# A change to a kernel

A Trainium2 kernel in raw Bass. Each change is traced through the code before it is run; then its result is given, and at the end why.

## The inputs

From the reference program:

~~~python
kernel_name = 'mk_gnn_resnorm_d1_gnn_r64_adf00f'
_drawn_inputs = setup_inputs
def setup_inputs(seed: int=0):
    np.random.seed(seed)
    _w = jnp.asarray
    def _rec_inputs():
        import jax
        import jax.numpy as jnp
        _gk = jax.random.key(seed)
        x = -0.0001006 + 1 * jax.random.normal(jax.random.fold_in(_gk, 1), (100000, 96), jnp.float32)
        src = jax.random.randint(jax.random.fold_in(_gk, 2), (50000,), 0, 100000, jnp.int32)
        dst = jnp.minimum((100000 * jax.random.uniform(jax.random.fold_in(_gk, 3), (50000,)) ** 2.0).astype(jnp.int32), 99999)
        _o = jnp.argsort(dst, stable=True)
        src = src[_o]
        dst = dst[_o]
        edge_attr_32 = 0.000196303 + 1.00016 * jax.random.normal(jax.random.fold_in(_gk, 11), (50000, 32), jnp.float32)
        return (x, src, dst, edge_attr_32)
    x, src, dst, edge_attr_32 = _rec_inputs()
    def _L0_gnn_setup():
        import jax, jax.numpy as jnp
        import numpy as np
        N, E = (50000, 12500)
        DIN = DOUT = 96
        DE = 32
        def _egnn_conv(x, src, dst, edge_attr, W_msg, W_edge, W_root, b):
            msg = x[src] @ W_msg + edge_attr @ W_edge
            agg = jax.ops.segment_max(msg, dst, num_segments=x.shape[0])
            agg = jnp.where(jnp.isneginf(agg), 0.0, agg)
            return agg + x @ W_root + b
        key = jax.random.key(seed)
        ks = jax.random.split(key, 10)
        rn = lambda k, sh, sc: jax.random.normal(k, sh, jnp.float32) * sc
        return {'X': rn(ks[0], (N, DIN), 1.0), 'edge_index': jax.random.randint(ks[1], (2, E), 0, N, jnp.int32), 'edge_attr': rn(ks[2], (E, DE), 1.0), 'W1_msg': rn(ks[3], (DIN, DOUT), DIN ** (-0.5)), 'W1_edge': rn(ks[4], (DE, DOUT), DE ** (-0.5)), 'W1_root': rn(ks[5], (DIN, DOUT), DIN ** (-0.5)), 'b1': jnp.zeros((DOUT,), jnp.float32), 'W2_msg': rn(ks[6], (DOUT, DOUT), DOUT ** (-0.5)), 'W2_edge': rn(ks[7], (DE, DOUT), DE ** (-0.5)), 'W2_root': rn(ks[8], (DOUT, DOUT), DOUT ** (-0.5)), 'b2': jnp.zeros((DOUT,), jnp.float32)}
    _L0_gnn_all = _L0_gnn_setup()
    _L0_gnn_in = {k: v for k, v in _L0_gnn_all.items() if k in ('W1_msg', 'W1_edge', 'W1_root', 'b1', 'W2_msg', 'W2_edge', 'W2_root', 'b2')}
    del _L0_gnn_all
    return {'x': x, 'src': src, 'dst': dst, 'edge_attr_32': edge_attr_32, 'L0_gnn_W1_msg': _L0_gnn_in['W1_msg'], 'L0_gnn_W1_edge': _L0_gnn_in['W1_edge'], 'L0_gnn_W1_root': _L0_gnn_in['W1_root'], 'L0_gnn_b1': _L0_gnn_in['b1'], 'L0_gnn_W2_msg': _L0_gnn_in['W2_msg'], 'L0_gnn_W2_edge': _L0_gnn_in['W2_edge'], 'L0_gnn_W2_root': _L0_gnn_in['W2_root'], 'L0_gnn_b2': _L0_gnn_in['b2']}
def setup_inputs(seed=0):
    import zlib
    import numpy as np
    out = dict(_drawn_inputs(seed))
    spreads = {'L0_gnn_b1': (0.0, 0.1), 'L0_gnn_b2': (0.0, 0.1)}
    factors = {}
    for name, (base, spread) in spreads.items():
        noise = np.random.default_rng([zlib.crc32(name.encode()), seed]).standard_normal(out[name].shape)
        drawn = base * np.exp(spread * noise) if base else spread * noise
        out[name] = jnp.asarray(drawn.astype(out[name].dtype))
    for name, factor in factors.items():
        out[name] = (out[name] * factor).astype(out[name].dtype)
    return out
~~~

## The kernel

This version passes the check below. Parts that the changes do not touch are left out, as marked.

~~~python
from contextlib import ExitStack
import concourse.bass as bass
from concourse import mybir
F32 = mybir.dt.float32
BF16 = mybir.dt.bfloat16
I32 = mybir.dt.int32
ALU = mybir.AluOpType
ACT = mybir.ActivationFunctionType
AX_X = mybir.AxisListType.X
P = 128
GROUP = 4
RI = 16
SB = P * RI
SPARE = 2 * SB
SLOPE = 0.01
EPS = 1e-5
BIG = 3.3895313892515355e38
DMA = 16
LAST = 6
META_STEPS = 21
NORM_STEPS = 3
BACK_STEP = 1
SCAN = GROUP * P
def gnn(nc, x, src, dst, edge_attr, weights, out):
    N, D = x.shape
    E, DE = edge_attr.shape
    K = D + DE
    NSB, E_LEFT = divmod(E, SB)
    NBL, N_LEFT = divmod(N, SB)
    EJ = 8
    EP, NP = E_LEFT // EJ, N_LEFT // RI
    assert K == P and EP * EJ == E_LEFT and NP * RI == N_LEFT and EP <= P and NP <= P
    assert NSB % 2 == 0 and NBL == 2 * NSB and NBL % LAST == 0
    HALF = RI // 2
    NG = RI // GROUP
    EG_LEFT = EJ // GROUP
    SB_USES = (NSB // 2 + 1, NSB // 2)
    EDGE_GROUPS = NSB * NG + EG_LEFT
    BLOCKS = NBL + 1
    MP = 125
    MC = E // MP
    assert MP * MC == E
    with ExitStack() as ctx:
        def sb(name, shape, dt):
            return ctx.enter_context(nc.sbuf_tensor(name, shape, dt))
        def psum(name, shape):
            return ctx.enter_context(nc.psum_tensor(name, shape, F32))
        def sem(name):
            return ctx.enter_context(nc.semaphore(name))
        def sems(name, n=2):
            return [sem(f"{name}{i}") for i in range(n)]
        root = [nc.dram_tensor(f"root{i}", (N + SPARE, D), F32, kind="Internal").ap() for i in range(2)]
        rows_to_dram = nc.dram_tensor("scatter_rows", (E,), I32, kind="Internal").ap()
        keep_dram = nc.dram_tensor("keep_row", (E,), BF16, kind="Internal").ap()
        needs_dram = nc.dram_tensor("needs_table", (BLOCKS, 2), I32, kind="Internal").ap()
# ... lines 56 to 64 left out
        src_now = sb("src_now", [P, 2, RI], I32)
        rows_now = sb("rows_now", [P, 2, RI], I32)
        stats = sb("stats", [P, RI, 6], F32)
        small = sb("small", [P, 2, 6, RI], F32)
        slopes = sb("slopes", [P, 1], F32)
        eps = sb("eps", [P, 1], F32)
        first = sb("first", [P, NSB + 1], I32)
        below = sb("below", [P, 2, NSB + 1], F32)
        share = sb("share", [P, 2, NSB + 1], F32)
        bound_i = sb("bound_i", [P, 1], I32)
        bound = sb("bound", [P, 1], F32)
        needs = sb("needs", [P, 2], I32)
        needs_f = sb("needs_f", [P, 2], F32)
        gathered = [shared[:, i * RI * K:(i + 1) * RI * K].rearrange("p (r k) -> p r k", k=K) for i in range(2)]
# ... lines 79 to 90 left out
        def meta(i, dt):
            a = flat[0:MP, meta_at - (i + 1) * MC:meta_at - i * MC]
            return a if dt is F32 else a.bitcast(dt)
        this_dst, next_dst, prev_dst, number = (meta(i, I32) for i in range(4))
# ... lines 95 to 105 left out
        preset, dst_in, meta_step, meta_out = sem("preset"), sem("dst_in"), sem("meta_step"), sem("meta_out")
        numbered, spare_zeroed = sem("numbered"), sem("spare_zeroed")
# ... lines 108 to 111 left out
        src_staged, rows_in, edges_turned = sems("src_staged"), sems("rows_in"), sems("edges_turned")
        attr_in, attr_placed = sem("attr_in"), sem("attr_placed")
        et_full, et_free, et_scaled = sems("et_full", NG - 1), sems("et_free"), sems("et_scaled")
        em_full, em_free = sem("em_full"), sem("em_free")
        keep_in, scan_part, scanned = sem("keep_in"), sem("scan_part"), sem("scanned")
        eb_full, eb_free = sem("eb_full"), sem("eb_free")
        pool_open = sem("pool_open")
        rows_staged = sems("rows_staged")
        staged, scattered = sems("staged"), [sems("scattered_a"), sems("scattered_b")]
        last_in, leaky_done = sems("last_in", 3), sem("leaky_done")
        y_full, y_free = sems("y_full", NG), [sems("y_free_a", NG), sems("y_free_b", NG)]
        vec_step, var_done, dev_done = sem("vec_step"), sem("var_done"), sem("dev_done")
        inverted, scaled = sem("inverted"), sem("scaled")
        out_stored = sems("out_stored")
        def blocks(a, width):
            return a[0:NBL * SB, :].rearrange("(b p r) d -> b p (r d)", p=P, r=width)
        def rows_left(a):
            return a[NBL * SB:N, :].rearrange("(p r) d -> p (r d)", r=RI)
# ... lines 130 to 138 left out
        dst_row = dst.rearrange("(a e) -> a e", a=1)
        LAYER_ROWS = ((NSB // 2 * RI + EJ) * DMA, NSB // 2 * RI * DMA)
        class Slot:
            def __init__(self, layer, it, odd):
                self.layer, self.odd, self.full = layer, odd, it is not None
                self.s = 2 * it + odd if self.full else NSB
                self.half = it if self.full else NSB // 2
                self.use = layer * SB_USES[odd] + self.half
                self.order = layer * (NSB + 1) + self.s
                self.ep, self.ej = (P, RI) if self.full else (EP, EJ)
                self.egroups = NG if self.full else EG_LEFT
                self.cols = self.ep * self.ej
                self.np = P if self.full else NP
                self.nblocks = 2 if self.full else 1
                self.ngroups = NG * self.nblocks
            def block(self, k):
                return 2 * self.s + k
            def block_use(self, k):
                return self.layer * (NSB + (1 if k == 0 else 0)) + self.s
            def ngroup_use(self, j):
                return self.layer * BLOCKS * (NG // 2) + self.block(j // NG) * (NG // 2) + (j % NG) // 2
            def root_use(self, j):
                return self.layer * BLOCKS + self.block(j // NG)
            def egroup_use(self, q):
                return self.layer * (EDGE_GROUPS // 2) + self.s * (NG // 2) + q // 2
            def egroup(self, q):
                return self.layer * EDGE_GROUPS + self.s * NG + q
            def rows(self):
                return self.layer * LAYER_ROWS[self.odd] + (self.half * RI + self.ej) * DMA
            def nodes_turned(self, j):
                if j % NG == NG - 1:
                    return block_turned[j // NG], self.block_use(j // NG) + 1
                return nt_full[j % NG], self.root_use(j) + 1
            def edges_turned(self, q):
                if q == self.egroups - 1:
                    return edges_turned[self.odd], self.use + 1
                return et_full[q], (self.order if q == 0 else self.layer * NSB + self.s) + 1
            def stages(self):
                if self.layer:
                    return SB_USES[self.odd] + (self.half + 1) * DMA
                return self.half + 1
            def scan_parts(self):
                return self.layer * (NSB * (NG - 1) + EG_LEFT - 1) + self.s * (NG - 1)
        def slots(body, eng, layer):
            for odd in range(2):
                body(Slot(layer, 0, odd))
            with eng.Fori(1, NSB // 2) as it:
                for odd in range(2):
                    body(Slot(layer, it, odd))
            body(Slot(layer, None, 0))
        def staggered(body, eng, layer):
            body(None, Slot(layer, 0, 0), None)
            body(Slot(layer, 0, 0), Slot(layer, 0, 1), None)
            body(Slot(layer, 0, 1), Slot(layer, 1, 0), Slot(layer, 0, 0))
            with eng.Fori(1, NSB // 2 - 1) as it:
                body(Slot(layer, it, 0), Slot(layer, it, 1), Slot(layer, it - 1, 1))
                body(Slot(layer, it, 1), Slot(layer, it + 1, 0), Slot(layer, it, 0))
            end = NSB // 2 - 1
            body(Slot(layer, end, 0), Slot(layer, end, 1), Slot(layer, end - 1, 1))
            body(Slot(layer, end, 1), Slot(layer, None, 0), Slot(layer, end, 0))
            body(Slot(layer, None, 0), None, Slot(layer, end, 1))
            body(None, None, Slot(layer, None, 0))
        def counts(t, n, back):
            groups = t.egroups if t else 0, n.ngroups if n else 0, back.egroups if back else 0
            return *groups, max(groups[0] + 1, groups[1] + 1, (BACK_STEP if t else 0) + groups[2])
        def stage(eng, t, copy):
            if isinstance(t.s, int) and t.s == 0:
                eng.wait_ge(block_turned[0], (t.layer + 1) * (NSB + 1))
                eng.wait_ge(block_turned[1], (t.layer + 1) * NSB)
            eng.wait_ge(eb_free, t.egroup(t.egroups))
            eng.wait_ge(scattered[t.layer][t.odd], t.half * RI * DMA)
            tiles = bass.ds(t.s * RI, t.ej)
            to, of = nodes_in[0:t.ep, t.odd, 0:t.ej * D], hold[0:t.ep, tiles, :].rearrange("p r d -> p (r d)")
            copy(to, of).then_inc(staged[t.odd], DMA if t.layer else 1)
        def root_to_sbuf(eng, t, j):
            bank, half = j % 2, (j % NG) // 2
            eng.wait_ge(no_full[bank], t.ngroup_use(j) + 1)
            if j % 2 == 0:
                eng.wait_ge(root_stored[half], DMA * t.root_use(j))
            at = slice((j % 2) * GROUP * D, (j % 2 + 1) * GROUP * D)
            to, of = root_out[0:t.np, half, at], no_ps[bank][0:t.np, 0:GROUP * D]
            return lambda copy: copy(to, of).then_inc(no_free[bank], 1)
        class Last:
            def __init__(self, it, k):
                it, k = it + k // LAST, k % LAST
                self.b = LAST * it + k
                self.use2, self.use3 = it * (LAST // 2) + k // 2, it * (LAST // 3) + k // 3
                self.k2, self.k3 = k % 2, k % 3
                self.full = not (isinstance(self.b, int) and self.b == NBL)
                self.n = P if self.full else NP
                self.there = not (isinstance(self.b, int) and self.b >= BLOCKS)
        def last_phase(eng, body):
            for k in range(LAST):
                body(0, k)
            with eng.Fori(1, NBL // LAST - 1) as it:
                for k in range(LAST):
                    body(it, k)
            for k in range(LAST + 1):
                body(NBL // LAST - 1, k)
        block = ctx.enter_context(nc.Block())
        @block.sync
        def _(sp):
            sp.dma_start(src_all[:, 0:NSB * RI].rearrange("p (s r) -> p s r", r=RI), src_full).then_inc(src_in, DMA)
            sp.wait_ge(preset, 1)
            sp.dma_start(src_all[0:EP, NSB * RI:NSB * RI + EJ], src_left).then_inc(src_in, DMA)
            for layer in range(2):
                w_msg, w_e, w_r, bias = weights[4 * layer:4 * layer + 4]
# ... lines 246 to 248 left out
                sp.dma_start(w_root[D:D + 1, layer, :], bias.rearrange("(a d) -> a d", a=1)).then_inc(weights_in, DMA)
            sp.dma_start(this_dst, dst.rearrange("(p c) -> p c", c=MC)).then_inc(dst_in, DMA)
            sp.wait_ge(preset, 3)
            last = (MP - 1) * MC
            sp.dma_start(next_dst[0:MP - 1, :], dst[1:last + 1].rearrange("(p c) -> p c", c=MC)).then_inc(dst_in, DMA)
            sp.dma_start(next_dst[MP - 1:MP, 0:MC - 1], dst_row[:, last + 1:E]).then_inc(dst_in, DMA)
            sp.dma_start(prev_dst[0:1, 1:MC], dst_row[:, 0:MC - 1]).then_inc(dst_in, DMA)
            sp.dma_start(prev_dst[1:MP, :], dst[MC - 1:E - 1].rearrange("(p c) -> p c", c=MC)).then_inc(dst_in, DMA)
            with nc.allow_non_contiguous_dma(reason="the first dst of each superblock"):
                sp.dma_start(first[0:BLOCKS, :], dst_row[:, 0:E:SB].to_broadcast([BLOCKS, NSB + 1])).then_inc(dst_in, DMA)
            sp.wait_ge(zeroed, 1)
            for layer in range(2):
                for i in range(SPARE // SB):
                    to = root[layer][N + i * SB:N + (i + 1) * SB, :].rearrange("(p r) d -> p (r d)", r=RI)
                    sp.dma_start(to, zero_rows).then_inc(spare_zeroed, DMA)
            sp.wait_ge(meta_step, META_STEPS)
            sp.dma_start(rows_to_dram.rearrange("(p c) -> p c", c=MC), target).then_inc(meta_out, DMA)
            sp.dma_start(keep_dram.rearrange("(p c) -> p c", c=MC), keep_all).then_inc(meta_out, DMA)
            sp.dma_start(needs_dram, needs[0:BLOCKS, :]).then_inc(meta_out, DMA)
            def loads(t):
                h = h_of[t.layer]
                for k in range(t.nblocks):
# ... lines 271 to 275 left out
                    if k == 0:
                        sp.wait_ge(attr_placed, t.order)
                        if t.full:
                            sp.dma_start(attr[:], attr_full[t.s]).then_inc(attr_in, DMA)
                        else:
                            sp.dma_start(attr[0:EP, 0:EJ * DE], attr_left).then_inc(attr_in, DMA)
            def load_rows(t):
                if t.layer:
                    stage(sp, t, sp.dma_start)
                sp.wait_ge(scattered[t.layer][t.odd], t.half * RI * DMA)
                if t.full:
                    sp.dma_start(rows_now[:, t.odd, :], to_full[t.s]).then_inc(rows_staged[t.odd], DMA)
                else:
                    sp.dma_start(rows_now[0:EP, t.odd, 0:EJ], to_left).then_inc(rows_staged[t.odd], DMA)
            for layer in range(2):
                slots(loads, sp, layer)
                slots(load_rows, sp, layer)
                if layer == 0:
                    for odd in range(2):
                        sp.wait_ge(scattered[0][odd], LAYER_ROWS[odd])
        @block.gpsimd
        def _(pool):
            nc.gpsimd.memset(ident[:], 0.0).then_inc(numbered, 1)
            pool.wait_ge(numbered, 1)
            nc.gpsimd.affine_select(out=ident[:], in_=ident[:], compare_op=ALU.not_equal, fill=1.0, base=0,
                                    pattern=[[-1, P]], channel_multiplier=1).then_inc(ident_done, 1)
            nc.gpsimd.iota(number, pattern=[[1, MC]], base=0, channel_multiplier=MC).then_inc(numbered, 1)
            nc.gpsimd.iota(bound_i[:], pattern=[[0, 1]], base=SB, channel_multiplier=SB).then_inc(numbered, 1)
            def gather(t):
                pool.wait_ge(src_staged[t.odd], t.layer * SB_USES[0] + t.half + 1)
                pool.wait_ge(edges_turned[t.odd], t.use)
                pool.sem_inc(pool_open, 1)
                for i in range(t.ej):
                    nc.gpsimd.indirect_dma_start(
                        out=gathered[t.odd][0:t.ep, i, 0:D], out_offset=None, in_=h_of[t.layer],
                        in_offset=bass.IndirectOffsetOnAxis(ap=src_now[0:t.ep, t.odd, i:i + 1], axis=0),
                    ).then_inc(rows_in[t.odd], DMA)
            def scatter(t):
                pool.wait_ge(staged[t.odd], t.stages())
                pool.wait_ge(rows_staged[t.odd], DMA * (t.use + 1))
                pool.sem_inc(pool_open, 1)
                for i in range(t.ej):
                    nc.gpsimd.indirect_dma_start(
                        out=root[t.layer],
                        out_offset=bass.IndirectOffsetOnAxis(ap=rows_now[0:t.ep, t.odd, i:i + 1], axis=0),
                        in_=nodes_in[0:t.ep, t.odd, i * D:(i + 1) * D], in_offset=None, compute_op=ALU.add,
                    ).then_inc(scattered[t.layer][t.odd], DMA)
            for layer in range(2):
                slots(gather, pool, layer)
                pool.wait_ge(spare_zeroed, 2 * (SPARE // SB) * DMA)
                for half in range(2):
                    pool.wait_ge(root_stored[half], (layer + 1) * BLOCKS * DMA)
                slots(scatter, pool, layer)
                for odd in range(2):
                    pool.wait_ge(scattered[layer][odd], LAYER_ROWS[odd])
        @block.tensor
        def _(pe):
            pe.wait_ge(ident_done, 1)
            pe.wait_ge(weights_in, 8 * DMA)
            pe.wait_ge(zeroed, 2)
            def turn_nodes(t, j):
                k, g, bank = j // NG, j % NG, j % 2
                if g == 0:
                    pe.wait_ge(block_in[k], DMA * (t.block_use(k) + 1))
                pe.wait_ge(nt_free[bank], t.ngroup_use(j))
                for i in range(GROUP):
                    at = (g * GROUP + i) * D
                    last = nc.tensor.transpose(nt_ps[bank][0:D, i * t.np:(i + 1) * t.np],
                                               nodes_in[0:t.np, k, at:at + D], ident[0:t.np, 0:t.np])
                last.then_inc(t.nodes_turned(j)[0], 1)
            def root_of(t, j):
                bank = j % 2
                pe.wait_ge(nt_free[bank], t.ngroup_use(j) + 1)
                pe.wait_ge(no_free[bank], t.ngroup_use(j))
                for i in range(GROUP):
                    last = nc.tensor.matmul(no_ps[bank][0:t.np, i * D:(i + 1) * D],
                                            nodes_t[0:D + 1, bank, i * t.np:(i + 1) * t.np],
                                            w_root[0:D + 1, t.layer, :], start=True, stop=True)
                last.then_inc(no_full[bank], 1)
            def turn_edges(t, q):
                bank = q % 2
                if q == 0:
                    pe.wait_ge(rows_in[t.odd], t.rows())
                    pe.wait_ge(attr_placed, t.order + 1)
                pe.wait_ge(et_free[bank], t.egroup_use(q))
                for i in range(GROUP):
                    last = nc.tensor.transpose(et_ps[bank][:, i * t.ep:(i + 1) * t.ep],
                                               gathered[t.odd][0:t.ep, q * GROUP + i, :], ident[0:t.ep, 0:t.ep])
                last.then_inc(t.edges_turned(q)[0], 1)
            def messages(t, q):
                bank = q % 2
                pe.wait_ge(et_free[bank], t.egroup_use(q) + 1)
                pe.wait_ge(em_free, t.egroup(q))
                ins = nc.tensor.matmul(em_ps[0:D, 0:GROUP * t.ep], w_edge[:, t.layer, :],
                                       edges_t[:, 0:GROUP * t.ep], start=True, stop=True)
                ins.then_inc(em_full, 1)
            def turn_back(t, q):
                pe.wait_ge(scanned, t.order + 1)
                pe.wait_ge(eb_free, t.egroup(q))
                for i in range(GROUP):
                    cols = msgs[t.odd][0:D, q * GROUP + i:t.cols:t.ej]
                    last = nc.tensor.transpose(eb_ps[0:t.ep, i * D:(i + 1) * D], cols, ident[0:D, 0:D])
                last.then_inc(eb_full, 1)
            def slot(t, n, back):
                egroups, ngroups, bgroups, steps = counts(t, n, back)
# ... lines 381 to 391 left out
                        turn_back(back, j - first_back)
            for layer in range(2):
                staggered(slot, pe, layer)
            pe.wait_ge(eb_free, 2 * EDGE_GROUPS)
            def add(it, k):
                t = Last(it, k)
                pe.wait_ge(leaky_done, t.b + 1)
                for g in range(NG):
                    pe.wait_ge(y_free[t.k2][g], t.use2)
                    cols = slice(g * GROUP * D, (g + 1) * GROUP * D)
                    y = y_ps[t.k2][g][0:t.n, 0:GROUP * D]
                    nc.tensor.matmul(y, ident[0:t.n, 0:t.n], last_x[t.k3][0:t.n, cols], start=True, stop=False)
                    nc.tensor.matmul(y, ident[0:t.n, 0:t.n], last_root[t.k3][0:t.n, cols], start=False,
                                     stop=True).then_inc(y_full[g], 1)
            last_phase(pe, add)
        @block.scalar
        def _(act):
            act.wait_ge(meta_out, 3 * DMA)
            def read_nodes(t, j):
                bank = j % 2
                act.wait_ge(*t.nodes_turned(j))
                act.wait_ge(no_full[bank], t.ngroup_use(j))
                cols = slice(0, GROUP * t.np)
                nc.scalar.activation(nodes_t[0:D, bank, cols], nt_ps[bank][0:D, cols], ACT.Copy,
                                     scale=SLOPE if t.layer else 1.0,
                                     ).then_inc((nt_scaled if t.layer else nt_free)[bank], 1)
            def read_edges(t, q):
                bank = q % 2
                act.wait_ge(*t.edges_turned(q))
                act.wait_ge(em_full, t.egroup(q))
                cols = slice(0, GROUP * t.ep)
                nc.scalar.activation(edges_t[:, cols], et_ps[bank][:, cols], ACT.Copy,
                                     scale=slopes[:, 0:1] if t.layer else 1.0,
                                     ).then_inc((et_scaled if t.layer else et_free)[bank], 1)
            def read_messages(t, q):
                act.wait_ge(em_full, t.egroup(q) + 1)
                if q == 0:
                    act.wait_ge(scanned, t.order)
                    view = keep_full[t.s] if t.full else keep_left
                    act.dma_start(keep[0:D, 0:t.cols], view.to_broadcast([D, t.cols])).then_inc(keep_in, DMA)
                to = msgs[t.odd][0:D, 0:t.cols].rearrange("d (p r) -> d p r", r=t.ej)[:, :, q * GROUP:(q + 1) * GROUP]
                nc.scalar.activation(to, em_ps[0:D, 0:GROUP * t.ep].rearrange("d (i p) -> d p i", i=GROUP),
                                     ACT.Copy).then_inc(em_free, 1)
            def read_root(t, j):
                root_to_sbuf(act, t, j)(nc.scalar.copy)
            def store_root(t, j):
                half = (j % NG) // 2
                act.wait_ge(no_free[0], t.ngroup_use(j - 1) + 1)
                act.wait_ge(no_free[1], t.ngroup_use(j) + 1)
                view = root[t.layer]
                at = slice(half * HALF * D, (half + 1) * HALF * D)
                if t.full:
                    to = blocks(view, RI)[t.block(j // NG)][:, at]
                else:
                    to = rows_left(view)[:, at]
                act.dma_start(to, root_out[0:t.np, half, :]).then_inc(root_stored[half], DMA)
            def slot(t, n, back):
                egroups, ngroups, bgroups, steps = counts(t, n, back)
# ... lines 450 to 460 left out
                            store_root(n, j - 2)
                    if t and j == 1:
                        store_root(t, t.ngroups - 1)
            for layer in range(2):
                staggered(slot, act, layer)
                if layer == 0:
                    slots(lambda t: stage(act, t, nc.scalar.copy), act, layer)
            act.wait_ge(eb_full, 2 * EDGE_GROUPS)
            def load(t, before=None):
                need = [act.value_load(needs_dram[bass.ds(t.b, 1), odd:odd + 1], min_val=1, max_val=LAYER_ROWS[odd])
                        for odd in range(2)]
                if before:
                    act.wait_ge(y_full[NG - 1], before.b + 1)
                for odd in range(2):
                    act.wait_ge(scattered[1][odd], need[odd])
                x_at = blocks(x, RI)[t.b] if t.full else rows_left(x)
                root_at = blocks(root[1], RI)[t.b] if t.full else rows_left(root[1])
                act.dma_start(last_root[t.k3][0:t.n, :], root_at).then_inc(last_in[t.k3], DMA)
                act.dma_start(last_x[t.k3][0:t.n, :], x_at).then_inc(last_in[t.k3], DMA)
            def deviation(t):
                act.wait_ge(var_done, t.b + 1)
                nc.scalar.activation(small[0:t.n, t.k2, 3, :], small[0:t.n, t.k2, 2, :], ACT.Sqrt,
                                     bias=eps[0:t.n, 0:1]).then_inc(dev_done, 1)
            def normalise(t, g):
                for i in range(GROUP):
                    r = g * GROUP + i
                    last = nc.scalar.activation(
                        last_out[t.k2][0:t.n, r * D:(r + 1) * D], y_ps[t.k2][g][0:t.n, i * D:(i + 1) * D],
                        ACT.Identity, bias=small[0:t.n, t.k2, 5, r:r + 1], scale=small[0:t.n, t.k2, 4, r:r + 1])
                last.then_inc(y_free[t.k2][g], 1)
            def finish(it, k):
                t, following, ahead = Last(it, k), Last(it, k + 1), Last(it, k + 4)
                act.wait_ge(scaled, t.b + 1)
                act.wait_ge(out_stored[t.k2], DMA * t.use2)
                for g in range(NG):
                    if g == NG - 1 and following.there:
                        deviation(following)
                    normalise(t, g)
                    if g == 0 and ahead.there:
                        load(ahead, following)
                act.wait_ge(y_free[t.k2][NG - 1], t.use2 + 1)
                out_at = blocks(out, RI)[t.b] if t.full else rows_left(out)
                act.dma_start(out_at, last_out[t.k2][0:t.n, :]).then_inc(out_stored[t.k2], DMA)
            for k in range(3):
                load(Last(0, k))
# ... lines 506 to 508 left out
            for k2 in range(2):
                act.wait_ge(out_stored[k2], DMA * ((BLOCKS + 1 - k2) // 2))
        @block.vector
        def _(dve):
# ... lines 513 to 519 left out
            nc.vector.memset(slopes[D:K, :], 1.0)
            nc.vector.memset(msgs[1][0:D, SB - 1:SB], -BIG).then_inc(zeroed, 1)
            def stage_src(s, odd, before):
                dve.wait_ge(rows_in[odd], before)
                nc.vector.tensor_copy(src_now[:, odd, :], src_all[:, bass.ds(s * RI, RI)]).then_inc(src_staged[odd], 1)
            def link(ins):
                link.n += 1
                ins.then_inc(meta_step, 1)
                dve.wait_ge(meta_step, link.n)
            link.n = 0
            def metadata():
                dve.wait_ge(dst_in, 6 * DMA)
                dve.wait_ge(numbered, 3)
                link(nc.vector.tensor_tensor(same_next, this_dst, next_dst, ALU.is_equal))
                link(nc.vector.tensor_scalar(number, number, SPARE - 1, None, ALU.bitwise_and))
                link(nc.vector.tensor_scalar(spare, number, float(N), None, ALU.add))
                link(nc.vector.tensor_tensor(step, spare, this_dst, ALU.subtract))
                link(nc.vector.tensor_tensor(step, step, same_next, ALU.mult))
                link(nc.vector.tensor_tensor(target, step, this_dst, ALU.add))
                link(nc.vector.tensor_tensor(same_prev, this_dst, prev_dst, ALU.is_equal))
                link(nc.vector.tensor_scalar(same_prev, same_prev, -0.5, 2.0, ALU.add, ALU.mult))
                link(nc.vector.tensor_scalar(keep_all, same_prev, BIG, None, ALU.mult))
                link(nc.vector.tensor_copy(bound[:], bound_i[:]))
                link(nc.vector.memset(share[:], 0.0))
                link(nc.vector.memset(share[:, 0, 0:NSB:2], float(RI * DMA)))
                link(nc.vector.memset(share[:, 1, 1:NSB:2], float(RI * DMA)))
                link(nc.vector.memset(share[:, 0, NSB:NSB + 1], float(EJ * DMA)))
                for odd in range(2):
                    link(nc.vector.tensor_scalar(below[0:BLOCKS, odd, :], first[0:BLOCKS, :], bound[0:BLOCKS, 0:1],
                                                 None, ALU.is_lt))
                    link(nc.vector.tensor_tensor(below[0:BLOCKS, odd, :], below[0:BLOCKS, odd, :],
                                                 share[0:BLOCKS, odd, :], ALU.mult))
                    link(nc.vector.tensor_reduce(needs_f[0:BLOCKS, odd:odd + 1], below[0:BLOCKS, odd, :], AX_X, ALU.add))
                link(nc.vector.tensor_scalar(needs[0:BLOCKS, :], needs_f[0:BLOCKS, :], 1.0, None, ALU.max))
                assert link.n == META_STEPS
            def place_attr(t):
                dve.wait_ge(attr_in, DMA * (t.order + 1))
                dve.wait_ge(edges_turned[t.odd], t.use)
                nc.vector.tensor_copy(gathered[t.odd][0:t.ep, 0:t.ej, D:K],
                                      attr[0:t.ep, 0:t.ej * DE].rearrange("p (r k) -> p r k", k=DE),
                                      ).then_inc(attr_placed, 1)
            def leaky_nodes(t, j):
                bank, cols = j % 2, slice(0, GROUP * t.np)
                dve.wait_ge(nt_scaled[bank], t.ngroup_use(j) - BLOCKS * (NG // 2) + 1)
                nc.vector.tensor_tensor(nodes_t[0:D, bank, cols], nt_ps[bank][0:D, cols], nodes_t[0:D, bank, cols],
                                        ALU.max).then_inc(nt_free[bank], 1)
            def leaky_edges(t, q):
                bank, cols = q % 2, slice(0, GROUP * t.ep)
                dve.wait_ge(et_scaled[bank], t.egroup_use(q) - EDGE_GROUPS // 2 + 1)
                nc.vector.tensor_tensor(edges_t[:, cols], et_ps[bank][:, cols], edges_t[:, cols],
                                        ALU.max).then_inc(et_free[bank], 1)
            def read_root(t, j):
                root_to_sbuf(dve, t, j)(nc.vector.tensor_copy)
# ... lines 573 to 585 left out
            def read_back(t, q):
                dve.wait_ge(eb_full, t.egroup(q) + 1)
                if t.full:
                    to = hold[:, bass.ds(t.s * RI + q * GROUP, GROUP), :]
                else:
                    to = hold[0:EP, NSB * RI + q * GROUP:NSB * RI + (q + 1) * GROUP, :]
                nc.vector.tensor_copy(to, eb_ps[0:t.ep, 0:GROUP * D].rearrange("p (r d) -> p r d", d=D)).then_inc(eb_free, 1)
            def slot(t, n, back):
# ... lines 594 to 598 left out
                for j in range(max(steps, egroups + 1 + scans)):
# ... lines 600 to 612 left out
                    if 0 <= j - egroups - 1 < scans:
                        scan(t, j - egroups - 1)
            dve.wait_ge(src_in, 2 * DMA)
            for layer in range(2):
                if layer == 0:
                    stage_src(0, 0, 0)
                    stage_src(1, 1, 0)
                    metadata()
                    dve.wait_ge(meta_out, 3 * DMA)
                    dve.wait_ge(spare_zeroed, 2 * (SPARE // SB) * DMA)
                else:
                    stage_src(0, 0, LAYER_ROWS[0])
                    stage_src(1, 1, LAYER_ROWS[1])
                staggered(slot, dve, layer)
            def leaky(t):
                dve.wait_ge(last_in[t.k3], 2 * DMA * (t.use3 + 1))
                r = last_root[t.k3][0:t.n, :]
                nc.vector.scalar_tensor_tensor(r, r, SLOPE, r, ALU.mult, ALU.max).then_inc(leaky_done, 1)
            def moments(it, k):
                t, ahead = Last(it, k), Last(it, k + 2)
                mean, diff, var, dev, inv, shift = (small[0:t.n, t.k2, i, :] for i in range(6))
                def step_done(ins, i):
                    ins.then_inc(vec_step, 1)
                    dve.wait_ge(vec_step, t.b * NORM_STEPS + i + 1)
                for g in range(NG):
                    dve.wait_ge(y_full[g], t.b + 1)
                    for i in range(GROUP):
                        last = nc.vector.bn_stats(stats[0:t.n, g * GROUP + i, :],
                                                  y_ps[t.k2][g][0:t.n, i * D:(i + 1) * D])
                step_done(last, 0)
                even, odd = stats[0:t.n, :, 1], stats[0:t.n, :, 4]
                if not (isinstance(t.b, int) and t.b < 2):
                    dve.wait_ge(y_free[t.k2][NG - 1], t.use2)
                nc.vector.tensor_tensor(diff, even, odd, ALU.subtract)
                nc.vector.tensor_tensor(mean, even, odd, ALU.add)
                step_done(nc.vector.tensor_tensor(var, stats[0:t.n, :, 2], stats[0:t.n, :, 5], ALU.add), 1)
                step_done(nc.vector.scalar_tensor_tensor(diff, diff, 0.25, diff, ALU.mult, ALU.mult), 2)
                nc.vector.scalar_tensor_tensor(var, var, 1.0 / D, diff, ALU.mult, ALU.add).then_inc(var_done, 1)
                if ahead.there:
                    leaky(ahead)
                dve.wait_ge(dev_done, t.b + 1)
                nc.vector.reciprocal(inv, dev).then_inc(inverted, 1)
                dve.wait_ge(inverted, t.b + 1)
                nc.vector.scalar_tensor_tensor(shift, mean, -0.5, inv, ALU.mult, ALU.mult).then_inc(scaled, 1)
            dve.wait_ge(eb_free, 2 * EDGE_GROUPS)
            leaky(Last(0, 0))
            leaky(Last(0, 1))
            last_phase(dve, moments)
_WEIGHTS = [f"L0_gnn_{w}" for w in ("W1_msg", "W1_edge", "W1_root", "b1", "W2_msg", "W2_edge", "W2_root", "b2")]
_INS = ["x", "src", "dst", "edge_attr_32"] + _WEIGHTS
def kernel(**inputs):
# ... lines 664 to 669 left out
    for name in _INS:
        a = _np.ascontiguousarray(inputs[name])
        arrays[f"in_{name}_dram"] = a
        args.append(nc.dram_tensor(f"in_{name}_dram", a.shape, _mybir.dt.from_np(a.dtype), kind="ExternalInput").ap())
    shape = inputs["x"].shape
    out = nc.dram_tensor("out_0_dram", tuple(shape), _mybir.dt.float32, kind="ExternalOutput").ap()
# ... lines 676 to 679 left out
~~~

## The check

Each version is built for the chip and then run in the instruction-level simulator with its race detector on. The run must end, and the outputs must be finite and agree with the reference within bounds. A version can fail by a data race, a semaphore race, a deadlock, NaN or inf, wrong values, a read of memory that it has not written, or a refusal by the build. The simulator fills memory that was never written with NaN and refuses most reads of bytes that still belong to an earlier tile.

## Change 1, to the kernel above

~~~diff
--- before.py
+++ after.py
@@ -17,7 +17,7 @@
 BIG = 3.3895313892515355e38
 DMA = 16
 LAST = 6
-META_STEPS = 21
+META_STEPS = 22
 NORM_STEPS = 3
 BACK_STEP = 1
 SCAN = GROUP * P
@@ -68,8 +68,8 @@
         small = sb("small", [P, 2, 6, RI], F32)
         slopes = sb("slopes", [P, 1], F32)
         eps = sb("eps", [P, 1], F32)
-        first = sb("first", [P, NSB + 1], I32)
-        below = sb("below", [P, 2, NSB + 1], F32)
+        ends = sb("ends", [P, NSB + 1], I32)
+        reach = sb("reach", [P, 2, NSB + 1], F32)
         share = sb("share", [P, 2, NSB + 1], F32)
         bound_i = sb("bound_i", [P, 1], I32)
         bound = sb("bound", [P, 1], F32)
@@ -115,7 +115,7 @@
         em_full, em_free = sem("em_full"), sem("em_free")
         keep_in, scan_part, scanned = sem("keep_in"), sem("scan_part"), sem("scanned")
         eb_full, eb_free = sem("eb_full"), sem("eb_free")
-        pool_open = sem("pool_open")
+        pool_open, stage_open = sem("pool_open"), sem("stage_open")
         rows_staged = sems("rows_staged")
         staged, scattered = sems("staged"), [sems("scattered_a"), sems("scattered_b")]
         last_in, leaky_done = sems("last_in", 3), sem("leaky_done")
@@ -173,10 +173,6 @@
                 if q == self.egroups - 1:
                     return edges_turned[self.odd], self.use + 1
                 return et_full[q], (self.order if q == 0 else self.layer * NSB + self.s) + 1
-            def stages(self):
-                if self.layer:
-                    return SB_USES[self.odd] + (self.half + 1) * DMA
-                return self.half + 1
             def scan_parts(self):
                 return self.layer * (NSB * (NG - 1) + EG_LEFT - 1) + self.s * (NG - 1)
         def slots(body, eng, layer):
@@ -186,6 +182,27 @@
                 for odd in range(2):
                     body(Slot(layer, it, odd))
             body(Slot(layer, None, 0))
+        class Turn:
+            def __init__(self, layer, it, odd):
+                self.layer, self.half, self.odd = layer, it, odd
+                number = 2 * it + odd
+                self.first = isinstance(number, int) and number == 0
+                self.full = not (isinstance(number, int) and number == (0 if layer else NSB))
+                self.s = NSB - number if layer else number
+                self.use = layer * SB_USES[odd] + it
+                self.ep, self.ej = (P, RI) if self.full else (EP, EJ)
+                self.before = 0 if isinstance(it, int) and it == 0 else it * RI * DMA
+                if layer and not odd and not self.first:
+                    self.before = self.before - (RI - EJ) * DMA
+                self.held = EDGE_GROUPS * (layer + 1) if layer or not self.full else (self.s + 1) * NG
+                self.staged = SB_USES[odd] + (it + 1) * DMA if layer else it + 1
+        def turns(body, eng, layer):
+            for odd in range(2):
+                body(Turn(layer, 0, odd))
+            with eng.Fori(1, NSB // 2) as it:
+                for odd in range(2):
+                    body(Turn(layer, it, odd))
+            body(Turn(layer, NSB // 2, 0))
         def staggered(body, eng, layer):
             body(None, Slot(layer, 0, 0), None)
             body(Slot(layer, 0, 0), Slot(layer, 0, 1), None)
@@ -202,11 +219,13 @@
             groups = t.egroups if t else 0, n.ngroups if n else 0, back.egroups if back else 0
             return *groups, max(groups[0] + 1, groups[1] + 1, (BACK_STEP if t else 0) + groups[2])
         def stage(eng, t, copy):
-            if isinstance(t.s, int) and t.s == 0:
+            if t.first:
                 eng.wait_ge(block_turned[0], (t.layer + 1) * (NSB + 1))
                 eng.wait_ge(block_turned[1], (t.layer + 1) * NSB)
-            eng.wait_ge(eb_free, t.egroup(t.egroups))
-            eng.wait_ge(scattered[t.layer][t.odd], t.half * RI * DMA)
+            eng.wait_ge(scattered[t.layer][t.odd], t.before)
+            eng.wait_ge(eb_free, t.held)
+            if t.layer:
+                eng.sem_inc(stage_open, 1)
             tiles = bass.ds(t.s * RI, t.ej)
             to, of = nodes_in[0:t.ep, t.odd, 0:t.ej * D], hold[0:t.ep, tiles, :].rearrange("p r d -> p (r d)")
             copy(to, of).then_inc(staged[t.odd], DMA if t.layer else 1)
@@ -221,12 +240,13 @@
         class Last:
             def __init__(self, it, k):
                 it, k = it + k // LAST, k % LAST
-                self.b = LAST * it + k
+                self.c = LAST * it + k
+                self.b = NBL - self.c
                 self.use2, self.use3 = it * (LAST // 2) + k // 2, it * (LAST // 3) + k // 3
                 self.k2, self.k3 = k % 2, k % 3
-                self.full = not (isinstance(self.b, int) and self.b == NBL)
+                self.full = not (isinstance(self.c, int) and self.c == 0)
                 self.n = P if self.full else NP
-                self.there = not (isinstance(self.b, int) and self.b >= BLOCKS)
+                self.there = not (isinstance(self.c, int) and self.c >= BLOCKS)
         def last_phase(eng, body):
             for k in range(LAST):
                 body(0, k)
@@ -254,8 +274,9 @@
             sp.dma_start(next_dst[MP - 1:MP, 0:MC - 1], dst_row[:, last + 1:E]).then_inc(dst_in, DMA)
             sp.dma_start(prev_dst[0:1, 1:MC], dst_row[:, 0:MC - 1]).then_inc(dst_in, DMA)
             sp.dma_start(prev_dst[1:MP, :], dst[MC - 1:E - 1].rearrange("(p c) -> p c", c=MC)).then_inc(dst_in, DMA)
-            with nc.allow_non_contiguous_dma(reason="the first dst of each superblock"):
-                sp.dma_start(first[0:BLOCKS, :], dst_row[:, 0:E:SB].to_broadcast([BLOCKS, NSB + 1])).then_inc(dst_in, DMA)
+            with nc.allow_non_contiguous_dma(reason="the last dst of each superblock"):
+                sp.dma_start(ends[0:BLOCKS, 0:NSB],
+                             dst_row[:, SB - 1:E:SB].to_broadcast([BLOCKS, NSB])).then_inc(dst_in, DMA)
             sp.wait_ge(zeroed, 1)
             for layer in range(2):
                 for i in range(SPARE // SB):
@@ -282,14 +303,15 @@
             def load_rows(t):
                 if t.layer:
                     stage(sp, t, sp.dma_start)
-                sp.wait_ge(scattered[t.layer][t.odd], t.half * RI * DMA)
+                else:
+                    sp.wait_ge(scattered[t.layer][t.odd], t.before)
                 if t.full:
                     sp.dma_start(rows_now[:, t.odd, :], to_full[t.s]).then_inc(rows_staged[t.odd], DMA)
                 else:
                     sp.dma_start(rows_now[0:EP, t.odd, 0:EJ], to_left).then_inc(rows_staged[t.odd], DMA)
             for layer in range(2):
                 slots(loads, sp, layer)
-                slots(load_rows, sp, layer)
+                turns(load_rows, sp, layer)
                 if layer == 0:
                     for odd in range(2):
                         sp.wait_ge(scattered[0][odd], LAYER_ROWS[odd])
@@ -300,7 +322,7 @@
             nc.gpsimd.affine_select(out=ident[:], in_=ident[:], compare_op=ALU.not_equal, fill=1.0, base=0,
                                     pattern=[[-1, P]], channel_multiplier=1).then_inc(ident_done, 1)
             nc.gpsimd.iota(number, pattern=[[1, MC]], base=0, channel_multiplier=MC).then_inc(numbered, 1)
-            nc.gpsimd.iota(bound_i[:], pattern=[[0, 1]], base=SB, channel_multiplier=SB).then_inc(numbered, 1)
+            nc.gpsimd.iota(bound_i[:], pattern=[[0, 1]], base=NBL * SB, channel_multiplier=-SB).then_inc(numbered, 1)
             def gather(t):
                 pool.wait_ge(src_staged[t.odd], t.layer * SB_USES[0] + t.half + 1)
                 pool.wait_ge(edges_turned[t.odd], t.use)
@@ -311,7 +333,7 @@
                         in_offset=bass.IndirectOffsetOnAxis(ap=src_now[0:t.ep, t.odd, i:i + 1], axis=0),
                     ).then_inc(rows_in[t.odd], DMA)
             def scatter(t):
-                pool.wait_ge(staged[t.odd], t.stages())
+                pool.wait_ge(staged[t.odd], t.staged)
                 pool.wait_ge(rows_staged[t.odd], DMA * (t.use + 1))
                 pool.sem_inc(pool_open, 1)
                 for i in range(t.ej):
@@ -325,7 +347,7 @@
                 pool.wait_ge(spare_zeroed, 2 * (SPARE // SB) * DMA)
                 for half in range(2):
                     pool.wait_ge(root_stored[half], (layer + 1) * BLOCKS * DMA)
-                slots(scatter, pool, layer)
+                turns(scatter, pool, layer)
                 for odd in range(2):
                     pool.wait_ge(scattered[layer][odd], LAYER_ROWS[odd])
         @block.tensor
@@ -395,7 +417,7 @@
             pe.wait_ge(eb_free, 2 * EDGE_GROUPS)
             def add(it, k):
                 t = Last(it, k)
-                pe.wait_ge(leaky_done, t.b + 1)
+                pe.wait_ge(leaky_done, t.c + 1)
                 for g in range(NG):
                     pe.wait_ge(y_free[t.k2][g], t.use2)
                     cols = slice(g * GROUP * D, (g + 1) * GROUP * D)
@@ -464,13 +486,13 @@
             for layer in range(2):
                 staggered(slot, act, layer)
                 if layer == 0:
-                    slots(lambda t: stage(act, t, nc.scalar.copy), act, layer)
+                    turns(lambda t: stage(act, t, nc.scalar.copy), act, layer)
             act.wait_ge(eb_full, 2 * EDGE_GROUPS)
             def load(t, before=None):
-                need = [act.value_load(needs_dram[bass.ds(t.b, 1), odd:odd + 1], min_val=1, max_val=LAYER_ROWS[odd])
+                need = [act.value_load(needs_dram[bass.ds(t.c, 1), odd:odd + 1], min_val=1, max_val=LAYER_ROWS[odd])
                         for odd in range(2)]
                 if before:
-                    act.wait_ge(y_full[NG - 1], before.b + 1)
+                    act.wait_ge(y_full[NG - 1], before.c + 1)
                 for odd in range(2):
                     act.wait_ge(scattered[1][odd], need[odd])
                 x_at = blocks(x, RI)[t.b] if t.full else rows_left(x)
@@ -478,7 +500,7 @@
                 act.dma_start(last_root[t.k3][0:t.n, :], root_at).then_inc(last_in[t.k3], DMA)
                 act.dma_start(last_x[t.k3][0:t.n, :], x_at).then_inc(last_in[t.k3], DMA)
             def deviation(t):
-                act.wait_ge(var_done, t.b + 1)
+                act.wait_ge(var_done, t.c + 1)
                 nc.scalar.activation(small[0:t.n, t.k2, 3, :], small[0:t.n, t.k2, 2, :], ACT.Sqrt,
                                      bias=eps[0:t.n, 0:1]).then_inc(dev_done, 1)
             def normalise(t, g):
@@ -490,7 +512,7 @@
                 last.then_inc(y_free[t.k2][g], 1)
             def finish(it, k):
                 t, following, ahead = Last(it, k), Last(it, k + 1), Last(it, k + 4)
-                act.wait_ge(scaled, t.b + 1)
+                act.wait_ge(scaled, t.c + 1)
                 act.wait_ge(out_stored[t.k2], DMA * t.use2)
                 for g in range(NG):
                     if g == NG - 1 and following.there:
@@ -539,17 +561,18 @@
                 link(nc.vector.tensor_tensor(same_prev, this_dst, prev_dst, ALU.is_equal))
                 link(nc.vector.tensor_scalar(same_prev, same_prev, -0.5, 2.0, ALU.add, ALU.mult))
                 link(nc.vector.tensor_scalar(keep_all, same_prev, BIG, None, ALU.mult))
+                link(nc.vector.memset(ends[:, NSB:], N))
                 link(nc.vector.tensor_copy(bound[:], bound_i[:]))
                 link(nc.vector.memset(share[:], 0.0))
                 link(nc.vector.memset(share[:, 0, 0:NSB:2], float(RI * DMA)))
                 link(nc.vector.memset(share[:, 1, 1:NSB:2], float(RI * DMA)))
                 link(nc.vector.memset(share[:, 0, NSB:NSB + 1], float(EJ * DMA)))
                 for odd in range(2):
-                    link(nc.vector.tensor_scalar(below[0:BLOCKS, odd, :], first[0:BLOCKS, :], bound[0:BLOCKS, 0:1],
-                                                 None, ALU.is_lt))
-                    link(nc.vector.tensor_tensor(below[0:BLOCKS, odd, :], below[0:BLOCKS, odd, :],
+                    link(nc.vector.tensor_scalar(reach[0:BLOCKS, odd, :], ends[0:BLOCKS, :], bound[0:BLOCKS, 0:1],
+                                                 None, ALU.is_ge))
+                    link(nc.vector.tensor_tensor(reach[0:BLOCKS, odd, :], reach[0:BLOCKS, odd, :],
                                                  share[0:BLOCKS, odd, :], ALU.mult))
-                    link(nc.vector.tensor_reduce(needs_f[0:BLOCKS, odd:odd + 1], below[0:BLOCKS, odd, :], AX_X, ALU.add))
+                    link(nc.vector.tensor_reduce(needs_f[0:BLOCKS, odd:odd + 1], reach[0:BLOCKS, odd, :], AX_X, ALU.add))
                 link(nc.vector.tensor_scalar(needs[0:BLOCKS, :], needs_f[0:BLOCKS, :], 1.0, None, ALU.max))
                 assert link.n == META_STEPS
             def place_attr(t):
@@ -633,15 +656,15 @@
                 mean, diff, var, dev, inv, shift = (small[0:t.n, t.k2, i, :] for i in range(6))
                 def step_done(ins, i):
                     ins.then_inc(vec_step, 1)
-                    dve.wait_ge(vec_step, t.b * NORM_STEPS + i + 1)
+                    dve.wait_ge(vec_step, t.c * NORM_STEPS + i + 1)
                 for g in range(NG):
-                    dve.wait_ge(y_full[g], t.b + 1)
+                    dve.wait_ge(y_full[g], t.c + 1)
                     for i in range(GROUP):
                         last = nc.vector.bn_stats(stats[0:t.n, g * GROUP + i, :],
                                                   y_ps[t.k2][g][0:t.n, i * D:(i + 1) * D])
                 step_done(last, 0)
                 even, odd = stats[0:t.n, :, 1], stats[0:t.n, :, 4]
-                if not (isinstance(t.b, int) and t.b < 2):
+                if not (isinstance(t.c, int) and t.c < 2):
                     dve.wait_ge(y_free[t.k2][NG - 1], t.use2)
                 nc.vector.tensor_tensor(diff, even, odd, ALU.subtract)
                 nc.vector.tensor_tensor(mean, even, odd, ALU.add)
@@ -650,9 +673,9 @@
                 nc.vector.scalar_tensor_tensor(var, var, 1.0 / D, diff, ALU.mult, ALU.add).then_inc(var_done, 1)
                 if ahead.there:
                     leaky(ahead)
-                dve.wait_ge(dev_done, t.b + 1)
+                dve.wait_ge(dev_done, t.c + 1)
                 nc.vector.reciprocal(inv, dev).then_inc(inverted, 1)
-                dve.wait_ge(inverted, t.b + 1)
+                dve.wait_ge(inverted, t.c + 1)
                 nc.vector.scalar_tensor_tensor(shift, mean, -0.5, inv, ALU.mult, ALU.mult).then_inc(scaled, 1)
             dve.wait_ge(eb_free, 2 * EDGE_GROUPS)
             leaky(Last(0, 0))
~~~

### Trace

1. The diff, in order.
 - `META_STEPS` goes from 21 to 22.
 - `first`/`below` become `ends`/`reach`, same shapes.
 - Semaphore `stage_open` is added.
 - `Slot.stages` goes; `Turn` and `turns` come in.
 - `stage` uses `t.first`, `t.before`, `t.held`, with a `sem_inc` in layer 1.
 - `Last` gets `c` (position) and `b = NBL - c`.
 - The `ends` DMA reads the last dst of each superblock.
 - `load_rows`, `scatter` and the act staging run over `turns`.
 - `bound_i` counts down from `NBL * SB`.
 - Waits in the last phase count with `c`.
 - A memset of `ends[:, NSB:]` is added, and `is_lt` becomes `is_ge`.

2. Constants: SB=2048, NSB=24, E_LEFT=848, EP=106, NBL=48, NP=106, BLOCKS=49, NG=4, SB_USES=(13,12), EDGE_GROUPS=98, LAYER_ROWS=(3200,3072).

3. Do the metadata steps add up? There are nine up to `keep_all`, then memset of `ends` 10, `bound` 11, four share memsets 15, six in the odd loop 21, and `needs` 22. The assert holds and sp's wait for 22 is the last step. `dst_in` still gets six DMAs, so `6 * DMA` stands.

4. Is `ends` fully written? `dst_row[:, SB - 1:E:SB]` takes 2047, 4095, ..., 49151, which is 24 elements for `ends[0:49, 0:24]`. Column 24 comes from the memset with N=100000, linked before its reader. The int32 memset and compare are DVE operations in SBUF with values below 2^24. All bytes that the compare reads have a writer.

5. Turn in layer 0. Numbers 0..23 give s=number, `before`=it*256, `held`=(s+1)*4, `staged`=it+1. The final Turn(0,12,0) gives s=24, not full, before 3072, held 98, staged 13. These match the old `half * RI * DMA`, `egroup(egroups)` and `stages()`.

6. Turn in layer 1.
 - Number 0: s=24, 106 partitions, 8 columns, before 0, staged 13+16.
 - Number 1: s=23, odd 1, before 0, staged 12+16.
 - Number 2: s=22, before 256-128=128, exactly the 8 DMAs of s=24.
 - Middle it=6, odd 0: s=12, before 1408 = 128+5*256.
 - Final it=12: s=0, full, before 2944; 256 more gives 3200. Odd ends at 12*256=3072.
 - `use` runs 13..25 and 12..23, so `rows_staged` counts agree.

7. Are nodes_in and rows_now safe to overwrite? `stage` waits `scattered[...] >= before`, so the previous scatter of that parity has finished all its reads. The rows DMA follows the same wait on sp. The first turn also waits both `block_turned` totals (50 and 48 for layer 1). Turn 1 follows it on sp, so one check covers both. Layer 0 scatters are waited for by sp before layer 1.

8. Does reversed reading of `hold` outrun its writer? `held`=196 means every `read_back` of both layers has finished, including s=24. Could this hang sp? Its layer 1 loads are issued by `slots(loads, sp, layer)` beforehand, and the layer 1 turning does not need the staging in the lines printed. Pool needs `root_stored`, which act issues earlier. No cycle appears.

9. `stage_open` is incremented only by sp and nobody waits on it. The increment stands between the waits and the DMA, as `pool_open` does on Pool. No count depends on it.

10. Do concurrent accumulating scatters meet on a row? The Trainium skill's DMA page says accumulates on the same bytes need a completion wait. Real targets are the last edge of each dst, so each row is named once. Spare rows use number & 4095, so even s use the lower 2048 and odd s the upper. NSB is even, so number parity equals s parity after reversal, and same-parity turns are serialised by `before`. No overlap.

11. Are `needs` right? The iota gives bound = 98304 - 2048*c = b*2048, the first row of block b. A superblock touches the block only if its last dst is at least that. Since dst is sorted, the set is a suffix, which reversed scattering finishes first. A middle sum is 128+256*k for odd 0, met only when those turns finished. At c=48 bound=0, giving 3200 and 3072, the maxima of `value_load`. Partitions above 48 hold negative bounds that no one uses.

12. Position c=0: bound 98304, `ends[24]`=100000, so odd 0 needs 128. Edge 49151 has dst near 100000*0.983^2, about 96640, below 98304. So odd 1 sums to 0 and becomes 1 by the max. Act then waits `scattered[1][1] >= 1`. Superblock 23 issues 16 unordered DMAs onto that semaphore, so any of them can meet it. Before the change, block 0 needed superblock 1 (first dst near 170) and got at least 256, so the 1 did not arise for it. Does data depend on it? Block 48 reads rows 98304..99999, and superblock 23 writes below that or at spare rows from 100000. No bytes do, and c=1 (bound 96256) waits 256 properly. Whether the detector objects to a partial-count wait that guards nothing remains the open risk; the wait itself is always met eventually.

13. Last phase indices: c=0 has b=48, n=106, `rows_left`. The loop has it=1..6, so c=6..41 and b=42..7. The tail c=42..48 gives b=6..0, and c=48 is full. `use2`, `use3`, `k2`, `k3` come from position, and the waits for `leaky_done`, `y_full`, `var_done`, `scaled`, `dev_done` and `inverted` use c+1. `ahead` at c+4 stops at 48. A 106-partition tile followed by a 128-partition one in the same slot is safe: loads, matmuls with `start=True`, stats and `small` all write 0:n before reading 0:n. `vec_step` counts c*3+i+1.

14. `last_x`, `last_root` and `hold` placement is in left-out lines. `load` still starts after `eb_full` 196 and its own waits; nothing printed shows an alias with `hold`. Kernel, loads, scan and slot are partly left out. No printed line still uses `first`, `below` or `stages()`.

15. Weighing: values, counts and order all close. The riskiest data access is the early root[1] read by `load`, closed by `act.wait_ge(scattered[1][odd], need[odd])` with suffix counts. The remaining danger is the wait of 1 in step 12, a possible semaphore race. The forecast is a pass, with that as the main alternative.

Verdict before the run: it passes the check (chance of passing: 64 in 100).

### Result

The version failed with a semaphore race.

~~~text
SemaphoreRace: Activation (I-5027) waits for semaphore $158 scattered_b1 >= 1, which can be met by Pool (I-1113) (incremented it to 16) and also by Pool (I-1149) (incremented it to 208): on hardware the wait may pass after either.
~~~

## Trying a fix

Step 12 found it: Activation's `scattered_b1 >= 1` is position 0's clamped `need[1]`; I-1113 (to 16) and I-1149 (to 208) belong to superblock 23's unordered scatter. Setting `ends` column 23 to N makes odd needs at least 256; raising the clamp would break the even 128.

~~~diff
--- before.py
+++ after.py
@@ -562,5 +562,5 @@
                 link(nc.vector.tensor_scalar(same_prev, same_prev, -0.5, 2.0, ALU.add, ALU.mult))
                 link(nc.vector.tensor_scalar(keep_all, same_prev, BIG, None, ALU.mult))
-                link(nc.vector.memset(ends[:, NSB:], N))
+                link(nc.vector.memset(ends[:, NSB - 1:], N))
                 link(nc.vector.tensor_copy(bound[:], bound_i[:]))
                 link(nc.vector.memset(share[:], 0.0))
~~~

Odd needs become whole multiples of 256 and even needs stay 128 plus multiples of 256, so each wait ends on a completed turn, and the next turn of that parity starts only after `before`. The write to column 23 follows the `dst_in` wait, and the step count stays 22. The extra wait at position 0 is for Pool work that needs nothing from the last phase. The remaining risk is a fault that the first message hid. Chance of passing: 85 in 100.

The patched version passed the check.

The passing run confirms that the wait of 1 was the fault and that no other fault lay behind it for the check; the patched version was not run on a chip. The patch cures it at its source: position 0 now waits for a whole turn. It gives up the overlap of that `load` with superblock 23's scatter, which touches no row of block 48. The clamp to 1.0 stays, now without effect.

## Why change 1 failed

A `wait_ge` races when an increment that it did not count is ordered neither after the wait nor after the increments that it counted, and can meet the wait in place of one of those. This is a settled point about such waits. `scatter` puts no wait between the DMAs of one turn, so only a turn's total is a sound threshold. Before the change, with these inputs, block 0's first-dst test counted superblock 1, and every other block had a larger bound. A chip would not read wrong data here; not run on a chip.

The trace in hindsight. Step 12 reached the exact wait, its value 1 and the 16 unordered DMAs. It then left the objection as an "open risk" because the wait guards no bytes. The check as printed lists a semaphore race separately from a data race and sets no such condition, so the fault should have weighed more before the run.

What step 11 states of the middle sums and the c=48 maximum holds; the sum of 0 at c=0 came up only in step 12. Step 15 is false where it says that values, counts and order all close: the count of 1 ends inside a turn. It ranked the race below a pass although step 12 had shown a wait that any of several unordered increments can meet. Step 12's comparison with the old code stands.

To carry over. When a semaphore threshold is computed from data and clamped to a minimum, evaluate it for the blocks with the smallest and the largest sum; a threshold inside a batch of unordered DMA increments is a semaphore race for this checker even if the wait guards no bytes.
